# A change to a kernel

A Trainium2 kernel in raw Bass for eight cores. Each change is traced through the code before it is run; then its result is given, and at the end why.

## The inputs

The reference program's inputs, by name, type and shape, before any split over the cores:

~~~text
x: float32 [1, 1024, 128]
ctx_1024: float32 [1, 6404, 128]
g_xattn: float32 [2]
g_ffn: float32 [2]
L0_xattn_Wq: float32 [128, 128]
L0_xattn_Wk: float32 [128, 128]
L0_xattn_Wv: float32 [128, 128]
L0_xattn_gru_wih: float32 [384, 128]
L0_xattn_gru_whh: float32 [384, 128]
L0_xattn_gru_bih: float32 [384]
L0_xattn_gru_bhh: float32 [384]
L0_xattn_slot_norm_w: float32 [128]
L0_xattn_input_norm_w: float32 [128]
L0_ffn_centroids: float32 [64, 128]
L0_ffn_expert_biases: float32 [64]
L0_ffn_Ws_up: float32 [128, 64]
L0_ffn_Ws_down: float32 [64, 128]
L0_ffn_W_up: float32 [64, 128, 64]
L0_ffn_W_down: float32 [64, 64, 128]
L1_xattn_Wq: float32 [128, 1024]
L1_xattn_Wkv: float32 [128, 2048]
L1_xattn_Wo: float32 [1024, 128]
L1_xattn_ln_g: float32 [128]
L1_xattn_ln_b: float32 [128]
L1_ffn_w_router: float32 [128, 8]
L1_ffn_w_gating: float32 [128, 8]
L1_ffn_w_gate: float32 [8, 128, 512]
L1_ffn_w_up: float32 [8, 128, 512]
L1_ffn_w_down: float32 [8, 512, 128]
~~~

## The kernel

This version passes the check below. Parts that the changes do not touch are left out, as marked.

~~~python
import math
import concourse.bass as bass
from concourse import mybir
from contextlib import ExitStack
FP32 = mybir.dt.float32
BF16 = mybir.dt.bfloat16
FP16 = mybir.dt.float16
ALU = mybir.AluOpType
ACT = mybir.ActivationFunctionType
AX = mybir.AxisListType
NCORES = 8
P = 128
D = 128
T = 1024
TT = T // P
TO = T // NCORES
M = 6404
FULL = M // P
TAIL = M - FULL * P
UT = -(-M // P)
# ... lines 21 to 23 left out
INNER = HEADS * DH
# ... lines 25 to 28 left out
VAL_SCALE = float(2 ** 20)
SLOT_EPS = 1e-6
# ... lines 31 to 33 left out
CPE = F1 // P
CH1 = E1 * CPE
assert TO == P and T == INNER and CPE == GT
C_WIN, C_WSLOT, C_BIR, C_BIZ, C_BIN, C_BHR, C_BHZ, C_BHN, C_LNG, C_LNB = range(10)
def top(ap):
    return ap.bitcast(BF16).rearrange("p (n b) -> p b n", b=2)[:, 1, :]
def half(h):
    return slice(512 * h, 512 * h + 512)
def tile(i):
    return slice(P * i, P * i + P)
def keep_awake(k, pe, bank, n):
    for _ in range(n):
        pe.matmul(k.ps[:, bank, :], k.zero_h[:, 0:P], k.zero_h[:, :], start=True, stop=True)
class Chain:
    def __init__(self, eng, sem, base=0):
        self.eng, self.sem, self.n = eng, sem, base
    def __call__(self, ins):
        self.n = self.n + 1
        ins.then_inc(self.sem, 1)
        self.eng.wait_ge(self.sem, self.n)
class Core:
# ... lines 55 to 58 left out
    def sem(self, name):
        return self.ctx.enter_context(self.nc.semaphore(name))
def build(nc, a, out):
    with ExitStack() as stack:
        k = Core(nc, stack)
        k.x = k.sb("x_rows", [P, TT, D])
        k.cols = k.sb("cols_sb", [P, 10])
# ... lines 66 to 77 left out
        k.zbias_neg = k.sb("gru_z_bias_less", [P, 1])
# ... lines 79 to 82 left out
        k.n_t = k.sb("ctx_ln_t", [P, UT, 2, P], FP16)
# ... lines 84 to 87 left out
        k.norm_sems = [k.sem(f"own_norm_{n}") for n in ("root", "row", "turned", "ready", "dve")]
        k.ps = stack.enter_context(nc.psum_tensor("ps", [P, 8, 512], FP32))
        k.ld_x, k.ld_small, k.ld_slot_w, k.ld_w0, k.ld_join = (k.sem(f"ld_{n}") for n in ("x", "small", "slot_w", "w0", "join"))
        with ExitStack() as l0:
            k.slots = k.sb("slots_t", [P, T], FP32, l0)
# ... lines 93 to 96 left out
            k.pth = k.sb("ctx_rms_t_hi", [P, UT * P], FP16, l0)
            k.ptl = k.sb("ctx_rms_t_lo", [P, UT * P], FP16, l0)
# ... lines 99 to 103 left out
            with ExitStack() as at:
                slot_attention(k, at, q)
        with ExitStack() as rest:
            k.w1 = k.sb("ffn1_w", [P, CH1, 3 * P], FP32, rest)
            k.ld_w1 = k.sem("ld_w1")
# ... lines 109 to 115 left out
R = 4
class SlotQueries:
    def __init__(self, k, scope):
        self.k = k
        self.qh, self.ql = (k.sb(n, [P, T], FP16, scope) for n in ("slot_qh", "slot_ql"))
        self.e = k.sb("slot_exps", [P, R, T], FP32, scope)
        self.el = k.sb("slot_exps_lo", [P, R, T], FP16, scope)
        self.t = [self.e[:, n, :] for n in range(R)] + [
            self.el[:, n:n + 2, :].rearrange("p a n -> p (a n)").bitcast(FP32) for n in range(0, R, 2)]
        self.slots_ready, self.sq, self.q_ps, self.ss, self.log, self.root, self.scaled, self.high, self.low = (
            k.sem(f"sq_{n}") for n in ("slots", "sq", "q_ps", "ss", "log", "root", "scaled", "high", "low"))
    def products(self, pe, it, h, q_bank):
        pe.wait_ge(self.slots_ready, 2 * it + h + 1)
        pe.matmul(self.k.ps[:, q_bank, :], self.k.wqk[:, :], self.k.slots[:, half(h)], start=True, stop=True).then_inc(self.q_ps, 1)
    def mean_squares(self, pe, it, h, ss_bank):
        pe.wait_ge(self.sq, 2 * it + h - 1)
        pe.matmul(self.k.ps[:, ss_bank, :], self.k.mean_w[:, :], self.t[0][:, half(h)], start=True, stop=True).then_inc(self.ss, 1)
    def square(self, act, it, h):
        act.wait_ge(self.slots_ready, 2 * it + h + 1)
        act.activation(self.t[0][:, half(h)], self.k.slots[:, half(h)], ACT.Square).then_inc(self.sq, 1)
    def roots(self, act, it, ss_banks):
# ... lines 137 to 143 stand in the diff
        n = 2 * it + h - 1
        dve.wait_ge(self.root, n)
        dve.wait_ge(self.q_ps, n)
        dve.scalar_tensor_tensor(out=self.t[3][:, half(h)], in0=self.k.ps[:, q_bank, :], scalar=self.k.win_s[:, :],
                                 in1=self.t[2][:, half(h)], op0=ALU.mult, op1=ALU.mult).then_inc(self.scaled, 1)
    def highs(self, act, it):
        for h in range(2):
            act.wait_ge(self.scaled, 2 * it + h - 1)
            act.activation(self.qh[:, half(h)], self.t[3][:, half(h)], ACT.Copy).then_inc(self.high, 1)
    def lows(self, dve, it):
        for h in range(2):
            dve.wait_ge(self.high, 2 * it + h - 1)
            dve.tensor_tensor(self.ql[:, half(h)], self.t[3][:, half(h)], self.qh[:, half(h)], ALU.subtract).then_inc(self.low, 1)
def prologue(k, scope, a, q):
    nc, ps = k.nc, k.ps
# ... lines 159 to 162 left out
    x_st = k.sb("n0_stats", [P, TT, 6], FP32, scope)
    x_mv = k.sb("n0_mv", [P, TT, 2], FP32, scope)
    x_sc = k.sb("n0_scale", [P, 2, TT], FP32, scope)
    x_rt = k.sb("n0_root", [P, 2, TT], FP32, scope)
    x_ms = k.sb("n0_mean_squares", [P, TT], FP32, scope)
    x_rs = k.sb("n0_rms_scale", [P, 3, TT], FP32, scope)
# ... lines 169 to 177 left out
    xr = free[:, 5 * INNER:5 * INNER + TT * D].rearrange("p (i d) -> p i d", d=D)
    wvo_sum = k.sb("wvo_sum", [P, D], FP32, scope)
    bias_b = wqv_t[:, 0:TO]
    k.ld_ctx = [k.sem(f"ld_ctx{c}") for c in range(len(CHUNKS))]
    consts, ident_ready, x_stats, x_aggr, x_root, x_scaled, x_ready, x_turned, ms_ready, xr_scaled, xr_ready, xr_turned, xr_copied, q_ps, q_high, d_ch, p_ch = (
        k.sem(n) for n in ("consts", "ident", "x_stats", "x_aggr", "x_root", "x_scaled", "x_ready", "x_turned", "ms_ready", "xr_scaled", "xr_ready", "xr_turned", "xr_copied",
                         "pro_q_ps", "pro_q_high", "pro_dve", "pro_pool"))
    w_turned, wt_ready, w_ps, w_copied = (k.sem(f"sw_{n}") for n in ("turned", "wt", "ps", "copied"))
    stats_done, aggr_done, mask_ready, msq_ready, roots_done, scaled, p_act, p_pool, p_turned, pth_done, ptl_done = (
        k.sem(f"c_{n}") for n in ("stats", "aggr", "mask", "msq", "roots", "scaled", "p_act", "p_pool", "turned", "pth", "ptl"))
    win_ready = k.sem("win_ready")
    vo_ps, vo_done, qk_ps, qk_done, sum_ps, sum_done, bias_ready = (
        k.sem(f"join_{n}") for n in ("vo_ps", "vo", "qk_ps", "qk", "sum_ps", "sum", "bias"))
    groups = [[(g, min(g + GT, hi)) for g in range(lo, hi, GT)] for lo, hi in CHUNKS]
    flat = [g for chunk in groups for g in chunk]
    first = [sum(len(g) for g in groups[:c]) for c in range(len(CHUNKS) + 1)]
    NB = 4
    X_BANK, WT_BANK, W_BANK, XR_BANK, Q_BANK, SUM_BANK = 4, 6, 7, 6, 4, 6
    JOIN = {"vo": (6, 6), "qk": (4, 4)}
    small = ((k.cols, "cols"), (k.gates, "gates"), (k.cent, "cent_t"), (k.bias_e, "bias_e"), (k.rout, "rout_w"))
    LASTC = len(CHUNKS) - 1
    def joined(which, r):
        return [(odd, slice(DH * odd, DH * odd + DH), JOIN[which][r] + odd) for odd in range(2)]
# ... lines 201 to 204 left out
    with nc.Block() as block:
        @block.sync
        def _(sp):
            sp.dma_start(k.x[:, :, :], a["x"].rearrange("(i p) d -> p i d", p=P)).then_inc(k.ld_x, 16)
            body = a["ctx"][0, 0:FULL * P, :].rearrange("(p j) d -> p j d", j=FULL)
            for c, (lo, hi) in enumerate(CHUNKS):
# ... lines 211 to 221 left out
        def _(pool):
# ... lines 223 to 230 left out
            for c, (lo, hi) in enumerate(CHUNKS):
# ... lines 232 to 235 left out
                if c == 0:
                    pool.wait_ge(xr_scaled, 1)
                    for i in range(TT):
                        pool.tensor_scalar(xr[:, i, :], k.x[:, i, :], x_rs[:, 1, i:i + 1], x_rs[:, 2, i:i + 1],
                                           ALU.mult, ALU.add).then_inc(xr_ready, 1)
        @block.vector
        def _(dve):
# ... lines 243 to 246 left out
            dve.memset(k.eps6[:, :], SLOT_EPS).then_inc(consts, 1)
# ... lines 248 to 265 left out
            def stats(c):
# ... lines 267 to 276 left out
                dve.scalar_tensor_tensor(out=msq[:, 0, lo:hi], in0=msq[:, 0, lo:hi], scalar=1e-6, in1=mv[:, lo:hi, 1],
                                         op0=ALU.add, op1=ALU.add).then_inc(msq_ready, 1)
                dve.memset(k.rows[:, lo:hi, D], VAL_SCALE)
            def scales(c):
# ... lines 281 to 286 left out
                dve.tensor_scalar(rms_v[:, lo:hi], recips[:, 0, lo:hi], VAL_SCALE, None, ALU.mult).then_inc(scaled, 1)
# ... lines 288 to 290 left out
                ins = dve.tensor_scalar(k.lnm[:, lo:hi], k.lnm[:, lo:hi], -1.0, 1.0, ALU.mult, ALU.add)
# ... lines 292 to 295 left out
            def lows(c):
                for n in range(first[c], first[c + 1]):
                    lo, hi = flat[n]
                    at = slice(lo * P, hi * P)
                    dve.wait_ge(pth_done, n + 1)
                    dve.scalar_tensor_tensor(out=k.ptl[:, at], in0=ps[:, n % NB, 0:(hi - lo) * P], scalar=1.0 / VAL_SCALE,
                                             in1=k.pth[:, at], op0=ALU.mult, op1=ALU.subtract).then_inc(ptl_done, 1)
# ... lines 303 to 311 left out
            dve.tensor_scalar(k.win_s[:, :], k.cols[:, C_WIN:C_WIN + 1], SLOT_SCALE, None, ALU.mult).then_inc(win_ready, 1)
# ... lines 313 to 321 left out
            for h in range(2):
                dve.wait_ge(q_high, h + 1)
                dve.scalar_tensor_tensor(out=q.ql[:, half(h)], in0=ps[:, Q_BANK + h, :], scalar=k.win_s[:, :],
                                         in1=q.qh[:, half(h)], op0=ALU.mult, op1=ALU.subtract).then_inc(q.low, 1)
# ... lines 326 to 328 left out
        def _(pe):
            def turn(c):
                for n in range(first[c], first[c + 1]):
# ... lines 332 to 338 left out
                    for j in range(lo, hi):
                        ins = pe.transpose(ps[:, n % NB, tile(j - lo)], k.rows[:, j, 0:D], k.ident[:, :])
                    ins.then_inc(p_turned, 1)
            def join(which, lhs, rhs, r, done):
                for s in range(INNER // P // 2):
                    c = r * (INNER // P // 2) + s
                    for odd, at, b in joined(which, r):
                        ins = pe.matmul(ps[:, b, tile(s)], lhs[at, c, :], rhs[at, c, :], start=True, stop=True)
                ins.then_inc(done, 1)
            pe.wait_ge(ident_ready, 1)
            for h in range(2):
                for i in range(4 * h, 4 * h + 4):
                    pe.wait_ge(x_ready, i + 1)
                    ins = pe.transpose(ps[:, X_BANK + h, tile(i - 4 * h)], xn[:, i, :], k.ident[:, :])
                ins.then_inc(x_turned, 1)
# ... lines 354 to 362 left out
            for h in range(2):
                for i in range(4 * h, 4 * h + 4):
                    pe.wait_ge(xr_ready, i + 1)
                    ins = pe.transpose(ps[:, XR_BANK + h, tile(i - 4 * h)], xr[:, i, :], k.ident[:, :])
                ins.then_inc(xr_turned, 1)
            turn(1)
            pe.wait_ge(q.slots_ready, 2)
            for h in range(2):
                pe.wait_ge(xr_copied, h + 1)
                pe.matmul(ps[:, Q_BANK + h, :], k.wqk[:, :], q.t[0][:, half(h)], start=True, stop=True).then_inc(q_ps, 1)
# ... lines 373 to 377 left out
            pe.wait_ge(q.low, 2)
# ... lines 379 to 381 left out
            for c in range(INNER // P):
                ins = pe.matmul(ps[:, SUM_BANK, 0:D], wv_t[:, c, :], wo[:, c, :], start=c == 0, stop=c == INNER // P - 1)
            ins.then_inc(sum_ps, 1)
# ... lines 385 to 390 left out
        def _(act):
            act.preload_act_table(ACT.Sqrt)
            act.wait_ge(consts, 1)
            act.wait_ge(x_aggr, TT)
            act.activation(x_rt[:, 0, :], x_mv[:, :, 1], ACT.Sqrt, bias=k.eps5[:, :]).then_inc(x_root, 1)
            act.wait_ge(x_scaled, 1)
            for i in range(TT):
                act.activation(xn[:, i, :], k.x[:, i, :], ACT.Identity, bias=x_sc[:, 1, i:i + 1],
                               scale=x_sc[:, 0, i:i + 1]).then_inc(x_ready, 1)
            act.wait_ge(ms_ready, 1)
            act.activation(x_rt[:, 1, :], x_ms[:, :], ACT.Sqrt, bias=k.eps6[:, :]).then_inc(x_root, 1)
# ... lines 402 to 405 left out
            def rows(c):
                lo, hi = CHUNKS[c]
                act.wait_ge(scaled, c + 1)
                for j in range(lo, hi):
                    if not on_pool(j):
                        act.activation(k.rows[:, j, 0:D], k.rows[:, j, 0:D], ACT.Copy, scale=rms_v[:, j:j + 1]).then_inc(p_act, 1)
            def highs(c):
                for n in range(first[c], first[c + 1]):
                    lo, hi = flat[n]
                    act.wait_ge(p_turned, n + 1)
                    act.activation(k.pth[:, lo * P:hi * P], ps[:, n % NB, 0:(hi - lo) * P], ACT.Copy,
                                   scale=1.0 / VAL_SCALE).then_inc(pth_done, 1)
            def copy_joined(which, m, r, done, copied, **scale):
                act.wait_ge(done, r + 1)
                for odd, _, b in joined(which, r):
                    act.activation(heads_of(m, r, odd), ps[:, b, :].rearrange("p (s d) -> p s d", d=D), ACT.Copy,
                                   **scale).then_inc(copied, 1)
# ... lines 423 to 427 left out
            for h in range(2):
                act.wait_ge(x_turned, h + 1)
                act.activation(k.slots[:, half(h)], ps[:, X_BANK + h, :], ACT.Copy).then_inc(q.slots_ready, 1)
# ... lines 431 to 434 left out
            act.activation(k.wqk[:, :], ps[:, W_BANK, 0:D], ACT.Copy, scale=k.cols[:, C_WSLOT:C_WSLOT + 1]).then_inc(w_copied, 1)
# ... lines 436 to 438 left out
            act.activation(k.wvi[:, :], ps[:, W_BANK, 0:3 * D], ACT.Copy, scale=k.cols[:, C_WIN:C_WIN + 1]).then_inc(w_copied, 1)
            highs(0)
            for h in range(2):
                act.wait_ge(xr_turned, h + 1)
                act.activation(q.t[0][:, half(h)], ps[:, XR_BANK + h, :], ACT.Copy).then_inc(xr_copied, 1)
# ... lines 444 to 447 left out
            for h in range(2):
                act.wait_ge(q_ps, h + 1)
                act.activation(q.qh[:, half(h)], ps[:, Q_BANK + h, :], ACT.Copy, scale=k.win_s[:, :]).then_inc(q_high, 1)
            copy_joined("vo", k.wvo, 0, vo_ps, vo_done, scale=k.cols[:, C_LNG:C_LNG + 1])
# ... lines 452 to 454 left out
            act.preload_act_table(ACT.Exp)
            copy_joined("vo", k.wvo, 1, vo_ps, vo_done, scale=k.cols[:, C_LNG:C_LNG + 1])
# ... lines 457 to 460 left out
            copy_sum(1, k.o_const)
def slot_attention(k, scope, sq):
    nc, ps, slots = k.nc, k.ps, k.slots
    wvi = k.wvi
    whh = [k.slot_w[:, D * (6 + n):D * (7 + n)] for n in range(3)]
    qh, ql, e, el, t, slots_ready = sq.qh, sq.ql, sq.e, sq.el, sq.t, sq.slots_ready
    LEAD = 3
    CUT, LAST_CUT = 192, 608
    def cut(j):
        return CUT if j < UT - 2 else LAST_CUT
    mx, nb, sums, rec = (k.sb(f"slot_{n}", [P, R, 1], FP32, scope) for n in ("mx", "nb", "sums", "rec"))
    vh, vl = (k.sb(n, [P, R, D + 1], FP16, scope) for n in ("slot_vh", "slot_vl"))
    v32 = k.sb("slot_v32", [P, D + 1], FP32, scope)
    den = k.sb("slot_den", [P, 2, TT], FP32, scope)
# ... lines 475 to 481 stand in the diff
    u_dve, u_act, ut_ps, ut_sb, r_ps, z_ps, n_ps, r_ready, z_ready, zh_ready, rh_ready, n_ready, g_dve, own_turned = (
# ... lines 483 to 489 stand in the diff
    LN_COUNT = (23, 23, UT - 46)
    LN_TILES = [{(8 if it == LAST else 2) * n: sum(LN_COUNT[:it]) + n for n in range(LN_COUNT[it])} for it in range(NITER)]
    def own_only(it):
        return it == LAST
    def tiles(it):
        return range(1 if own_only(it) else TT)
    def halves(it):
# ... lines 497 to 504 stand in the diff
        return (0, 2, 6) if own_only(it) else (0, 2)
    def pair(it, j):
        return score_banks(it)[j % len(score_banks(it))]
    def ln_tile(it, j):
        return LN_TILES[it].get(j)
    def ln_bank(it):
        return 5 if own_only(it) else 7
    with nc.Block() as block:
        @block.tensor
        def _(pe):
            for it in range(NITER):
                n0, own = it * UT, own_only(it)
                if it:
                    sq.products(pe, it, 0, 2)
                    for h in range(2):
                        sq.mean_squares(pe, it, h, h)
                    sq.products(pe, it, 1, 3)
                def scores(j):
# ... lines 523 to 536 stand in the diff
                        if i == 0:
                            pe.wait_ge(vh_ready, n0 + j + 1)
                        pe.matmul(acc[i], top(e[:, q, tile(i)]), vh[:, q, :], start=False, stop=False, skip_group_check=True)
                    for i in tiles(it):
                        if i == 0:
                            pe.wait_ge(vl_ready, n0 + j + 1)
                        pe.matmul(acc[i], top(e[:, q, tile(i)]), vl[:, q, :], start=False, stop=False, skip_group_check=True)
                    for i in tiles(it):
                        if i == 0 and own:
                            pe.wait_ge(el_dve if j % 2 else el_pool, j // 2 + 1)
                        elif i == 0:
                            pe.wait_ge(el_ready, n0 + j + 1)
                        ins = pe.matmul(acc[i], el[:, q, tile(i)], vh[:, q, :], start=False, stop=False, skip_group_check=True)
                    ins.then_inc(pv_done, 1)
                def turn_ln(n):
# ... lines 552 to 554 left out
                    if n >= 1:
                        pe.wait_ge(nt_done, n)
                    pe.matmul(ps[:, ln_bank(it), 0:P], k.n_rows[:, n, 0, :], k.ident_h[:, :], start=True, stop=True)
                    pe.matmul(ps[:, ln_bank(it), P:2 * P], k.n_rows[:, n, 1, :], k.ident_h[:, :], start=True, stop=True).then_inc(nt_ps, 1)
                for n in [i % (1 if own else 3) for i in range(AWAKE if it else 3)]:
                    pe.matmul(ps[:, ACC + n, :], k.zero_h[:, 0:P], k.zero_h[:, :], start=True, stop=False, skip_group_check=True)
                width = halves(it)[0].stop
                def gate(bank, n, h, of_slots, first, stop):
                    lhs, rhs = (whh[n], slots) if of_slots else (wvi[:, n * D:n * D + D], t[4])
                    return pe.matmul(ps[:, bank + h, 0:width], lhs, rhs[:, halves(it)[h]], start=first, stop=stop)
                def early_gates(j):
                    if j in GATES_BESIDE:
                        bank, n = GATES_BESIDE[j]
                        pe.wait_ge(exp_done, n0 + j + 1)
                        for h in range(len(halves(it))):
                            gate(bank, n, h, True, True, False)
                for j in range(LEAD):
                    scores(j)
                if own:
                    for j in range(UT + 1):
                        if j + LEAD < UT:
                            scores(j + LEAD)
                        if j >= 1:
                            early_gates(j - 1)
                            values(j - 1)
                        turn_ln(ln_tile(it, j - 3))
                        if j >= UT - AWAKE_LAST:
                            pe.wait_ge(nt_done, UT)
                            keep_awake(k, pe, ln_bank(it), 1 if j + LEAD < UT else 3 if j < UT else AWAKE_LAST)
# ... lines 584 to 611 stand in the diff
        def _(act):
# ... lines 613 to 619 stand in the diff
                    sq.highs(act, it)
                def turned_ln(n):
                    if n is None:
                        return
                    act.wait_ge(nt_ps, n + 1)
                    act.activation(k.n_t[:, n, :, :], ps[:, ln_bank(it), 0:2 * P].rearrange("p (a n) -> p a n", a=2),
                                   ACT.Copy).then_inc(nt_done, 1)
                def ln_high(n):
                    if n is not None:
                        act.activation(k.n_rows[:, n, 0, :], k.rows[:, n, 0:D], ACT.Identity, bias=k.lnm[:, n:n + 1],
                                       scale=k.lnr[:, n:n + 1]).then_inc(nh_ready, 1)
                def exps(j):
                    b = pair(it, j)
                    act.wait_ge(nb_ready, n0 + j + 1)
                    if j >= R:
                        act.wait_ge(pv_done, n0 + j - R + 1)
                    act.activation(e[:, j % R, :].rearrange("p (h n) -> p h n", h=2), ps[:, b:b + 2, :],
                                   ACT.Exp, bias=nb[:, j % R, :], accum_out=sums[:, j % R, :]).then_inc(exp_done, 1)
                def rows_high(j):
                    act.wait_ge(rec_ready, n0 + j + 1)
                    act.activation(vh[:, j % R, :], k.rows[:, j, :], ACT.Copy, scale=rec[:, j % R, :]).then_inc(vh_ready, 1)
                if own:
# ... lines 642 to 644 left out
                        if j >= 1:
                            rows_high(j - 1)
                        turned_ln(ln_tile(it, j - 6))
                        ln_high(ln_tile(it, j))
                else:
                    for j in range(UT):
                        exps(j)
                        rows_high(j)
                        turned_ln(ln_tile(it, j - 4))
                        ln_high(ln_tile(it, j))
                act.preload_act_table(ACT.Sigmoid)
                if it == 0:
                    act.activation(k.tg[:, :], k.gates[:, :], ACT.Tanh)
                r, z, hn_r, n_t, u_t, z_not = t
                g0, width = gates_before(it), halves(it)[0].stop
# ... lines 660 to 670 stand in the diff
                    act.activation(u_t[:, at], ps[:, GN + h, 0:width], ACT.Copy).then_inc(ut_sb, 1)
                for h, at in enumerate(halves(it)):
                    act.wait_ge(r_ps, g0 + h + 1)
                    act.activation(r[:, at], ps[:, GR + h, 0:width], ACT.Sigmoid, bias=k.bsum[:, 0:1]).then_inc(r_ready, 1)
                    if h:
# ... lines 676 to 682 stand in the diff
        def _(pool):
            for it in range(NITER):
                n0, own = it * UT, own_only(it)
                def ln_low(n):
                    if n is None:
                        return
                    if n >= 1:
                        pool.wait_ge(nl_ready, n)
                    pool.tensor_scalar(n32[:, :], k.rows[:, n, 0:D], k.lnr[:, n:n + 1], k.lnm[:, n:n + 1],
                                       ALU.mult, ALU.add).then_inc(n32_ready, 1)
                    pool.wait_ge(n32_ready, n + 1)
                    pool.wait_ge(nh_ready, n + 1)
                    pool.tensor_tensor(k.n_rows[:, n, 1, :], n32[:, :], k.n_rows[:, n, 0, :], ALU.subtract).then_inc(nl_ready, 1)
                for j in range(UT):
                    q = j % R
                    if own:
                        if j >= R:
                            pool.wait_ge(pv_done, n0 + j - R + 1)
                        if j % 2 == 0:
                            pool.wait_ge(exp_done, n0 + j + 1)
                            pool.tensor_tensor(el[:, q, 0:TO], e[:, q, 0:TO], top(e[:, q, 0:TO]), ALU.subtract).then_inc(el_pool, 1)
                        if j:
                            pool.wait_ge(vl_ready, n0 + j)
                        pool.wait_ge(rec_ready, n0 + j + 1)
                        pool.tensor_scalar(v32[:, :], k.rows[:, j, :], rec[:, q, :], None, ALU.mult).then_inc(v32_ready, 1)
                        pool.wait_ge(v32_ready, j + 1)
                        pool.wait_ge(vh_ready, n0 + j + 1)
                        pool.tensor_tensor(vl[:, q, :], v32[:, :], vh[:, q, :], ALU.subtract).then_inc(vl_ready, 1)
                        ln_low(ln_tile(it, j))
                        continue
                    pool.wait_ge(exp_done, n0 + j + 1)
                    if j >= R:
                        pool.wait_ge(pv_done, n0 + j - R + 1)
                    at = slice(cut(j), T)
                    pool.tensor_tensor(el[:, q, at], e[:, q, at], top(e[:, q, at]), ALU.subtract).then_inc(el_ready, 1)
# ... lines 718 to 724 stand in the diff
            for it in range(NITER):
                n0, own = it * UT, own_only(it)
                if it:
                    for h in range(2):
                        sq.scale(dve, it, h, 2 + h)
                    sq.lows(dve, it)
                def shift(j):
                    q, b = j % R, pair(it, j)
                    dve.wait_ge(s_ready, n0 + j + 1)
                    m_chain(dve.tensor_reduce(mx[:, q, :], ps[:, b:b + 2, :], AX.XY, ALU.max))
                    if j >= R:
                        dve.wait_ge(exp_done, n0 + j - R + 1)
                    dve.tensor_scalar(nb[:, q, :], mx[:, q, :], -1.0, LIFT, ALU.mult, ALU.add).then_inc(nb_ready, 1)
                def scaled(j):
                    q = j % R
                    dve.wait_ge(exp_done, n0 + j + 1)
                    if j >= R:
                        dve.wait_ge(pv_done, n0 + j - R + 1)
                    dve.reciprocal(rec[:, q, :], sums[:, q, :]).then_inc(rec_ready, 1)
                    if own:
                        if j % 2:
                            dve.tensor_tensor(el[:, q, 0:TO], e[:, q, 0:TO], top(e[:, q, 0:TO]), ALU.subtract).then_inc(el_dve, 1)
                        return
                    at = slice(0, cut(j))
                    dve.tensor_tensor(el[:, q, at], e[:, q, at], top(e[:, q, at]), ALU.subtract)
                    dve.wait_ge(rec_ready, n0 + j + 1)
                    dve.wait_ge(vh_ready, n0 + j + 1)
                    dve.scalar_tensor_tensor(out=vl[:, q, :], in0=k.rows[:, j, :], scalar=rec[:, q, :],
                                             in1=vh[:, q, :], op0=ALU.mult, op1=ALU.subtract).then_inc(vl_ready, 1)
                ahead = 2 if own else 1
                for j in range(ahead):
                    shift(j)
                for j in range(UT):
                    if own:
                        scaled(j)
                    if j + ahead < UT:
# ... lines 761 to 791 stand in the diff
class OwnNorm:
    CHAINED = 4
    def __init__(self, k, scope, use):
        self.k, self.use = k, use
        self.xn = k.sb(f"n{use}_rows", [P, D], FP32, scope)
        self.st = k.sb(f"n{use}_st", [P, 6], FP32, scope)
        self.mv = k.sb(f"n{use}_mv", [P, 2], FP32, scope)
        self.sc = k.sb(f"n{use}_sc", [P, 2], FP32, scope)
        self.root = k.sb(f"n{use}_root", [P, 1], FP32, scope)
        self.root_ready, self.row_ready, self.turned, self.ready, self.d_ch = k.norm_sems
    def vector(self, dve):
        chain, k, mv, sc = Chain(dve, self.d_ch, self.CHAINED * (self.use - 1)), self.k, self.mv, self.sc
        chain(dve.bn_stats(self.st[:, :], k.x[:, 0, :]))
        chain(dve.bn_aggr(mv[:, :], self.st[:, :]))
        dve.wait_ge(self.root_ready, self.use)
        chain(dve.reciprocal(sc[:, 0:1], self.root[:, :]))
        chain(dve.scalar_tensor_tensor(out=sc[:, 1:2], in0=mv[:, 0:1], scalar=-1.0, in1=sc[:, 0:1], op0=ALU.mult, op1=ALU.mult))
        dve.tensor_scalar(self.xn[:, :], k.x[:, 0, :], sc[:, 0:1], sc[:, 1:2], ALU.mult, ALU.add).then_inc(self.row_ready, 1)
    AWAKE = 9
    def tensor(self, pe, bank):
        keep_awake(self.k, pe, bank, self.AWAKE)
        pe.wait_ge(self.row_ready, self.use)
        pe.transpose(self.k.ps[:, bank, 0:TO], self.xn[:, :], self.k.ident[:, :]).then_inc(self.turned, 1)
    def scalar(self, act, bank, after=ACT.Exp):
        act.wait_ge(self.d_ch, self.CHAINED * (self.use - 1) + 2)
        act.activation(self.root[:, :], self.mv[:, 1:2], ACT.Sqrt, bias=self.k.eps5[:, :]).then_inc(self.root_ready, 1)
        act.preload_act_table(after)
        act.wait_ge(self.turned, self.use)
        act.activation(self.k.xo_t[:, :], self.k.ps[:, bank, 0:TO], ACT.Copy).then_inc(self.ready, 1)
class FirstExperts:
    UP, TURN, Y = 0, 4, 6
    AHEAD = 4
    def __init__(self, k, scope):
# ... lines 825 to 828 left out
        self.up_ready, self.in_ready, self.h_ready, self.turned, self.ht_ready, self.down_done, self.cw_ready = (
            k.sem(f"f0_{n}") for n in ("up", "in", "h", "turned", "ht", "down", "cw"))
    def cols(self, g):
        return slice(0, len(self.groups[g]) * P)
    def up(self, pe, g):
# ... lines 834 to 836 left out
        out = self.k.ps[:, self.UP + g % self.AHEAD, self.cols(g)].rearrange("p (c n) -> p c n", n=P)
        pe.matmul(out, self.k.xo_t[:, :], self.k.w0[:, cs[0]:cs[-1] + 1, 0:P], start=True, stop=True).then_inc(self.up_ready, 1)
    def turn(self, pe, g):
# ... lines 840 to 842 left out
        for s, _ in enumerate(self.groups[g]):
            ins = pe.transpose(self.k.ps[:, self.TURN + g % 2, tile(s)], self.h[:, g % 2, tile(s)], self.k.ident[:, :])
        ins.then_inc(self.turned, 1)
    def down(self, pe, g):
        pe.wait_ge(self.ht_ready, g + 1)
        for s, c in enumerate(self.groups[g]):
            ins = pe.matmul(self.k.ps[:, self.Y, 0:D], self.ht[:, g % 2, tile(s)], self.k.w0[:, c, P:2 * P],
                            start=c == 0, stop=c == CH0 - 1)
        ins.then_inc(self.down_done, 1)
# ... lines 852 to 862 left out
    def scalar(self, act):
        ps, n = self.k.ps, len(self.groups)
        def inner(g):
# ... lines 866 to 868 left out
            act.activation(self.inner[:, g % 2, self.cols(g)], ps[:, self.UP + g % self.AHEAD, self.cols(g)], ACT.Silu).then_inc(self.in_ready, 1)
        def turned(g):
# ... lines 871 to 873 left out
            act.activation(self.ht[:, g % 2, self.cols(g)], ps[:, self.TURN + g % 2, self.cols(g)], ACT.Copy).then_inc(self.ht_ready, 1)
# ... lines 875 to 879 left out
    def vector(self, dve):
        for g, cs in enumerate(self.groups):
# ... lines 882 to 889 left out
def first_ffn(k, scope, a):
    nc, ps = k.nc, k.ps
# ... lines 892 to 896 left out
    aff_ready, e_ready, zero, d_ch = (k.sem(f"top_{n}") for n in ("aff", "exp", "zero", "dve"))
    NORM_BANK, AFF_BANK = 6, 7
    aff = ps[:, AFF_BANK, 0:E0]
    with nc.Block() as block:
# ... lines 901 to 914 left out
        def _(act):
            norm.scalar(act, NORM_BANK, ACT.Silu)
            act.wait_ge(d_ch, 1)
            act.activation(sig[:, :], aff, ACT.Tanh, scale=0.5).then_inc(e_ready, 1)
# ... lines 919 to 939 left out
class SecondExperts:
    GATE, UP, Y = 0, 2, 4
    def __init__(self, k, scope):
# ... lines 943 to 945 left out
        self.up_ready, self.in_ready, self.h_ready, self.down_done, self.summed, self.cw_ready = (
            k.sem(f"f1_{n}") for n in ("up", "in", "h", "down", "summed", "cw"))
    def up(self, pe, e):
# ... lines 949 to 951 left out
        for m, bank in enumerate((self.GATE, self.UP)):
            for s in range(CPE):
                ins = pe.matmul(k.ps[:, bank + e % 2, tile(s)], k.w1[:, CPE * e + s, tile(m)], k.xo_t[:, :], start=True, stop=True)
            ins.then_inc(self.up_ready, 1)
    def down(self, pe, e):
# ... lines 957 to 960 left out
        for s in range(CPE):
            ins = pe.matmul(k.ps[:, self.Y + e % 2, 0:D], self.h[:, e % 2, tile(s)], k.w1[:, CPE * e + s, tile(2)],
                            start=s == 0, stop=s == CPE - 1)
        ins.then_inc(self.down_done, 1)
# ... lines 965 to 977 left out
    def vector(self, dve):
# ... lines 979 to 985 left out
        def summed(e):
# ... lines 987 to 991 left out
            return dve.scalar_tensor_tensor(out=k.x[:, 0, :], in0=k.ps[:, self.Y + e % 2, 0:D], scalar=self.cw[:, e:e + 1],
                                            in1=k.x[:, 0, :], op0=ALU.mult, op1=ALU.add).then_inc(self.summed, 1)
# ... lines 994 to 999 left out
    nc, ps = k.nc, k.ps
# ... lines 1001 to 1051 left out
def cross_attention(k, scope):
    nc, ps = k.nc, k.ps
# ... lines 1054 to 1062 left out
    qh, ql = (k.sb(n, [P, 2, 512], FP16, scope) for n in ("q_shifted_hi", "q_shifted_lo"))
    e = k.sb("x_exps", [P, R, 512], FP32, scope)
    el = k.sb("x_exps_lo", [P, R, 512], FP16, scope)
# ... lines 1066 to 1074 left out
    SUM_STEP, SUM_HEADS = 3, 2
    DVE_EVERY = 4
    AWAKE, AWAKE_SUMS, AWAKE_END = 5, 4, 9
    def width(n):
# ... lines 1079 to 1104 left out
    s_ready, exp_done, pool_low, dve_low, pv_done = (k.sem(f"x_{n}") for n in ("s", "exp", "pool_low", "dve_low", "pv"))
    side_ready, side_free, kz_ready, qh_ready, ql_ready, o_copied, o_done, y_ch, d_ch = (
        k.sem(f"x_{n}") for n in ("side_ready", "side_free", "kz", "qh", "ql", "o_copied", "o_done", "y", "dve"))
    NORM_BANK, Q_BANK = 7, 0
    with nc.Block() as block:
        @block.tensor
        def _(pe):
            norm.tensor(pe, NORM_BANK)
            pe.wait_ge(norm.ready, norm.use)
            def queries(n):
                for i, h in enumerate(HEAD_GROUPS[n]):
                    ins = pe.matmul(ps[:, Q_BANK + n, tile(i)], k.wqk_h[:, h, :], k.xo_t[:, :], start=True, stop=True)
                ins.then_inc(qk_ps, 1)
            queries(0)
            def side(use):
# ... lines 1120 to 1123 left out
                if kind == "max":
# ... lines 1125 to 1127 left out
                    ins = pe.matmul(o[:, 0:(hi - lo) * P].rearrange("p (t n) -> p t n", n=P), q, k.n_t[:, lo:hi, 0, :],
                                    start=True, stop=True)
                    if g == G - 1:
                        at = (hi - lo) * P
                        ins = pe.matmul(o[:, at:at + TAIL], q, k.n_t[:, FULL, 0, P - TAIL:P], start=True, stop=True)
                elif kind == "shift":
                    pe.wait_ge(kz_ready, n + 1)
                    for i, h in enumerate(HEAD_GROUPS[n]):
                        ins = pe.matmul(o[:, tile(i)], kz[:, h, :], k.ident_h[:, :], start=True, stop=True)
                else:
                    pe.wait_ge(o_copied, n + 1)
                    for i, h in enumerate(heads_of_sum(n, m)):
                        ins = pe.matmul(o[:, (D + 1) * i:(D + 1) * (i + 1)], o_sum[:, tile(SUM_HEADS * m + i)],
# ... lines 1141 to 1152 left out
            def values(u):
                n, j = divmod(u, UT)
                q, w = u % R, width(n)
                if j == 0 and n >= 2:
                    pe.wait_ge(o_copied, n - 1)
                o, eh = ps[:, ACC + n % 2, 0:w], top(e[:, q, 0:w])
                pe.wait_ge(exp_done, u + 1)
                pe.matmul(o, k.n_rows[:, j, 0, :], eh, start=j == 0, stop=False)
                pe.matmul(o, k.n_rows[:, j, 1, :], eh, start=False, stop=False)
                pe.wait_ge(dve_low if is_dve(u) else pool_low, lows_till(u))
                pe.matmul(o, k.n_rows[:, j, 0, :], el[:, q, 0:w], start=False, stop=j == UT - 1).then_inc(pv_done, 1)
# ... lines 1164 to 1185 left out
        def _(act):
# ... lines 1187 to 1191 left out
            def high(n):
# ... lines 1193 to 1223 left out
        def _(dve):
# ... lines 1225 to 1258 left out
            def low(n):
# ... lines 1260 to 1326 left out
~~~

## The check

Each version is built for the chip and then run in the instruction-level simulator with its race detector on. The run must end, and the outputs must be finite and agree with the reference within bounds. A version can fail by a data race, a semaphore race, a deadlock, NaN or inf, wrong values, a read of memory that it has not written, or a refusal by the build. The simulator fills memory that was never written with NaN and refuses most reads of bytes that still belong to an earlier tile. The race detector takes semaphore waits and drains, with what follows from them, as order. Queue order serves between TensorE's matmuls and transposes, except in the row-tile case below; on another engine it does not order a compute instruction's write after an earlier compute instruction's read, whatever the distance. It also counts as data races, when nothing orders them, two engines on one PSUM bank and 32-partition quadrant, reads included; two matmuls from different row tiles of one tiling mode into one bank and quadrant; and two Pool instructions in which different Q7 cores both read or both write the same 16 partitions, the cores being counted from each operand's start partition. A wait on an engine's compute instruction covers its earlier compute instructions. Most reads of SBUF or PSUM bytes last written under another tensor's name are refused, padding included.

## Change 1, to the kernel above

~~~diff
--- before.py
+++ after.py
@@ -137,7 +137,6 @@
         for h in range(2):
             act.wait_ge(self.ss, 2 * it + h - 1)
             act.activation(self.t[1][:, half(h)], self.k.ps[:, ss_banks[h], :], ACT.Ln, bias=self.k.eps6[:, :]).then_inc(self.log, 1)
-        for h in range(2):
             act.wait_ge(self.log, 2 * it + h - 1)
             act.activation(self.t[2][:, half(h)], self.t[1][:, half(h)], ACT.Exp, scale=-0.5).then_inc(self.root, 1)
     def scale(self, dve, it, h, q_bank):
@@ -475,7 +474,7 @@
     n32 = k.sb("ctx_ln_f32", [P, D], FP32, scope)
     s_ready, nb_ready, exp_done, el_ready, rec_ready, vh_ready, vl_ready, pv_done, m_dve, v32_ready = (
         k.sem(f"sm_{n}") for n in ("s", "nb", "exp", "el", "rec", "vh", "vl", "pv", "dve", "v32"))
-    den_ready = k.sem("sg_den")
+    den_ready, zn_ready, nz_ready, acc_done, gh_ps = (k.sem(f"sg_{n}") for n in ("den", "zn", "nz", "acc", "gh_ps"))
     el_dve, el_pool = k.sem("sm_el_dve"), k.sem("sm_el_pool")
     n32_ready, nh_ready, nl_ready, nt_ps, nt_done = (
         k.sem(f"cn_{n}") for n in ("n32", "nh", "nl", "nt_ps", "nt_done"))
@@ -483,7 +482,7 @@
         k.sem(f"sg_{n}") for n in ("u_dve", "u_act", "ut_ps", "ut_sb", "r_ps", "z_ps", "n_ps", "r", "z", "zh", "rh", "n", "dve", "own_turned"))
     ACC = 4
     acc = [ps[:, ACC + i // 3, (D + 1) * (i % 3):(D + 1) * (i % 3) + D + 1] for i in range(TT)]
-    AWAKE, AWAKE_GATES, AWAKE_LAST = 18, 10, 5
+    AWAKE, AWAKE_GATES, AWAKE_LAST = 9, 10, 5
     GR, GZ, GN, GH = 0, 2, 4, 6
     GATES_BESIDE = {UT - 2: (GZ, 1), UT - 1: (GR, 0)}
     LAST = NITER - 1
@@ -497,8 +496,11 @@
         return [slice(0, TO)] if own_only(it) else [half(0), half(1)]
     def gates_before(it):
         return 2 * it
+    def dens_before(it):
+        return 3 * it
     def u_on_act(i):
         return i // 3 == 1
+    LAST_OF_BANK = (2, 5, 7)
     def u_before(it, on_act):
         return it * sum(u_on_act(i) == on_act for i in range(TT))
     def score_banks(it):
@@ -523,14 +525,37 @@
                     held = len(score_banks(it))
                     if j >= held:
                         pe.wait_ge(exp_done, n0 + j - held + 1)
+                    if j == 0 and it:
+                        for h in range(2):
+                            pe.wait_ge(sq.high, 2 * it + h - 1)
+                            o = ps[:, pair(it, j) + h, :]
+                            pe.matmul(o, k.pth[:, tile(j)], qh[:, half(h)], start=True, stop=False)
+                            pe.matmul(o, k.ptl[:, tile(j)], qh[:, half(h)], start=False, stop=False)
+                        for h in range(2):
+                            pe.wait_ge(sq.low, 2 * it + h + 1)
+                            ins = pe.matmul(ps[:, pair(it, j) + h, :], k.pth[:, tile(j)], ql[:, half(h)], start=False, stop=True)
+                        ins.then_inc(s_ready, 1)
+                        return
                     for h in range(2):
                         if j == 0:
-                            pe.wait_ge(sq.low, it * 2 + h + 1)
+                            pe.wait_ge(sq.low, h + 1)
                         o = ps[:, pair(it, j) + h, :]
                         pe.matmul(o, k.pth[:, tile(j)], qh[:, half(h)], start=True, stop=False)
                         pe.matmul(o, k.pth[:, tile(j)], ql[:, half(h)], start=False, stop=False)
                         ins = pe.matmul(o, k.ptl[:, tile(j)], qh[:, half(h)], start=False, stop=True)
                     ins.then_inc(s_ready, 1)
+                def last_values():
+                    j, q = UT - 1, (UT - 1) % R
+                    pe.wait_ge(vh_ready, n0 + j + 1)
+                    pe.wait_ge(vl_ready, n0 + j + 1)
+                    pe.wait_ge(el_ready, n0 + j + 1)
+                    for i in range(TT):
+                        pe.matmul(acc[i], top(e[:, q, tile(i)]), vh[:, q, :], start=False, stop=False, skip_group_check=True)
+                        pe.matmul(acc[i], top(e[:, q, tile(i)]), vl[:, q, :], start=False, stop=False, skip_group_check=True)
+                        ins = pe.matmul(acc[i], el[:, q, tile(i)], vh[:, q, :], start=False, stop=False, skip_group_check=True)
+                        if i in LAST_OF_BANK:
+                            ins.then_inc(acc_done, 1)
+                    pe.sem_inc(pv_done, 1)
                 def values(j):
                     q = j % R
                     for i in tiles(it):
@@ -584,28 +609,36 @@
                 else:
                     for j in range(UT):
                         early_gates(j)
-                        values(j)
+                        if j == UT - 1:
+                            last_values()
+                        else:
+                            values(j)
                         if j + LEAD < UT:
                             scores(j + LEAD)
                         turn_ln(ln_tile(it, j - 1))
-                    pe.wait_ge(nt_done, sum(LN_COUNT[:it + 1]))
-                    gate(GH, 2, 1, True, True, True)
                 for i in tiles(it):
-                    by_act = sum(u_on_act(m) for m in range(max(i + 1, 3 if i < 4 else 6)))
-                    pe.wait_ge(u_dve, u_before(it, False) + (1 if own else max(i + 1, 3 if i < 4 else 6) - by_act))
-                    if by_act and not own:
+                    copied = 1 if own else max(i + 1, 3 if i < 4 else 6)
+                    by_act = 0 if own else sum(u_on_act(m) for m in range(copied))
+                    pe.wait_ge(u_dve, u_before(it, False) + copied - by_act)
+                    if by_act:
                         pe.wait_ge(u_act, u_before(it, True) + by_act)
                     ins = pe.transpose(ps[:, GN + i // 4, tile(i % 4)], t[3][:, tile(i)], k.ident[:, :])
                     if i % 4 == 3 or own:
                         ins.then_inc(ut_ps, 1)
-                gate(GH, 2, 0, True, True, True)
+                if own:
+                    gate(GH, 2, 0, True, True, True)
+                else:
+                    pe.wait_ge(nt_done, sum(LN_COUNT[:it + 1]))
+                    gate(GH, 2, 1, True, True, True)
                 for h in range(len(halves(it))):
                     pe.wait_ge(ut_sb, gates_before(it) + h + 1)
                     gate(GR, 0, h, False, False, True).then_inc(r_ps, 1)
+                    if h == 0 and not own:
+                        gate(GH, 2, 0, True, True, True).then_inc(gh_ps, 1)
                     gate(GZ, 1, h, False, False, True).then_inc(z_ps, 1)
                     gate(GN, 2, h, False, True, True).then_inc(n_ps, 1)
-                pe.wait_ge(r_ready, gates_before(it) + 1)
-                keep_awake(k, pe, GR, AWAKE_GATES)
+                pe.wait_ge(z_ready, gates_before(it) + 1)
+                keep_awake(k, pe, GZ, AWAKE_GATES)
             pe.wait_ge(slots_ready, 2 * NITER + 1)
             pe.transpose(ps[:, 0, 0:P], slots[:, 0:TO], k.ident[:, :]).then_inc(own_turned, 1)
         @block.scalar
@@ -613,7 +646,7 @@
             for it in range(NITER):
                 n0, own = it * UT, own_only(it)
                 if it:
-                    act.preload_act_table(ACT.Ln)
+                    act.preload_act_table_set("natural_log_exp_and_others")
                     for h in range(2):
                         sq.square(act, it, h)
                     sq.roots(act, it, (0, 1))
@@ -660,11 +693,11 @@
                 last = len(halves(it)) - 1
                 def new(h, at):
                     act.wait_ge(rh_ready, g0 + h + 1)
-                    act.activation(n_t[:, at], hn_r[:, at], ACT.Tanh, bias=k.cols[:, C_BIN:C_BIN + 1]).then_inc(n_ready, 1)
+                    act.activation(ps[:, GR + h, 0:width], hn_r[:, at], ACT.Tanh, bias=k.cols[:, C_BIN:C_BIN + 1]).then_inc(n_ready, 1)
                 if not own:
-                    act.wait_ge(den_ready, it + 1)
                     for i in tiles(it):
                         if u_on_act(i):
+                            act.wait_ge(den_ready, dens_before(it) + i // 3 + 1)
                             act.activation(n_t[:, tile(i)], acc[i][:, 0:D], ACT.Copy, scale=den[:, 1, i:i + 1]).then_inc(u_act, 1)
                 for h, at in enumerate(halves(it)):
                     act.wait_ge(ut_ps, g0 + h + 1)
@@ -676,7 +709,6 @@
                         new(h - 1, halves(it)[h - 1])
                     act.wait_ge(z_ps, g0 + h + 1)
                     act.activation(z[:, at], ps[:, GZ + h, 0:width], ACT.Sigmoid, bias=k.bsum[:, 1:2]).then_inc(z_ready, 1)
-                    act.activation(z_not[:, at], ps[:, GZ + h, 0:width], ACT.Sigmoid, bias=k.zbias_neg[:, :], scale=-1.0)
                 new(last, halves(it)[last])
             act.preload_act_table(ACT.Sqrt)
         @block.gpsimd
@@ -718,7 +750,8 @@
                     ln_low(ln_tile(it, j))
                 for h, at in enumerate(halves(it)):
                     pool.wait_ge(z_ready, gates_before(it) + h + 1)
-                    pool.tensor_tensor(t[1][:, at], t[1][:, at], slots[:, at], ALU.mult).then_inc(zh_ready, 1)
+                    pool.tensor_scalar(t[5][:, at], t[1][:, at], -1.0, 1.0, ALU.mult, ALU.add).then_inc(zn_ready, 1)
+                    pool.tensor_tensor(t[3][:, at], t[1][:, at], slots[:, at], ALU.mult).then_inc(zh_ready, 1)
         @block.vector
         def _(dve):
             m_chain, g_chain = Chain(dve, m_dve), Chain(dve, g_dve)
@@ -761,31 +794,55 @@
                         shift(j + ahead)
                     if not own:
                         scaled(j)
-                r, zh, hn_r, n_t, u_t, z_not = t
+                r, z, hn_r, zh, u_t, z_not = t
+                n_t = zh
                 g0, width = gates_before(it), halves(it)[0].stop
-                dve.wait_ge(pv_done, n0 + UT)
-                for n in range(1 if own else 3):
+                def denominators(n):
+                    if own:
+                        dve.wait_ge(pv_done, n0 + UT)
+                    else:
+                        dve.wait_ge(acc_done, 3 * it + n + 1)
                     m = min(3, len(tiles(it)) - 3 * n)
+                    of = slice(3 * n, 3 * n + m)
                     sums_n = ps[:, ACC + n, 0:m * (D + 1)].rearrange("p (i d) -> p i d", d=D + 1)[:, :, D]
-                    ins = dve.tensor_scalar(den[:, 0, 3 * n:3 * n + m], sums_n, SLOT_EPS * VAL_SCALE, None, ALU.add)
-                g_chain(ins)
-                dve.reciprocal(den[:, 1, 0:len(tiles(it))], den[:, 0, 0:len(tiles(it))]).then_inc(den_ready, 1)
-                dve.wait_ge(den_ready, it + 1)
-                for i in tiles(it):
-                    if own or not u_on_act(i):
+                    g_chain(dve.tensor_scalar(den[:, 0, of], sums_n, SLOT_EPS * VAL_SCALE, None, ALU.add))
+                    dve.reciprocal(den[:, 1, of], den[:, 0, of]).then_inc(den_ready, 1)
+                def averages(n):
+                    dve.wait_ge(den_ready, dens_before(it) + n + 1)
+                    for i in range(3 * n, min(3 * n + 3, len(tiles(it)))):
                         dve.tensor_scalar(n_t[:, tile(i)], acc[i][:, 0:D], den[:, 1, i:i + 1], None, ALU.mult).then_inc(u_dve, 1)
+                denominators(0)
+                if not own:
+                    denominators(1)
+                averages(0)
+                if not own:
+                    denominators(2)
+                    averages(2)
+                def less_z(h):
+                    dve.wait_ge(n_ready, g0 + h + 1)
+                    dve.wait_ge(zn_ready, g0 + h + 1)
+                    n = ps[:, GR + h, 0:width]
+                    dve.tensor_tensor(n, n, z_not[:, halves(it)[h]], ALU.mult).then_inc(nz_ready, 1)
+                def new_slots(h):
+                    dve.wait_ge(nz_ready, g0 + h + 1)
+                    dve.wait_ge(zh_ready, g0 + h + 1)
+                    at = halves(it)[h]
+                    dve.tensor_tensor(slots[:, at], ps[:, GR + h, 0:width], zh[:, at], ALU.add).then_inc(slots_ready, 1)
                 for h, at in enumerate(halves(it)):
                     dve.wait_ge(r_ready, g0 + h + 1)
+                    if not own:
+                        dve.wait_ge(gh_ps, it + 1)
                     g_chain(dve.scalar_tensor_tensor(out=hn_r[:, at], in0=ps[:, GH + h, 0:width],
                                                      scalar=k.cols[:, C_BHN:C_BHN + 1], in1=r[:, at],
                                                      op0=ALU.add, op1=ALU.mult))
+                    if h:
+                        less_z(h - 1)
                     dve.wait_ge(n_ps, g0 + h + 1)
                     dve.tensor_tensor(hn_r[:, at], ps[:, GN + h, 0:width], hn_r[:, at], ALU.add).then_inc(rh_ready, 1)
-                for h, at in enumerate(halves(it)):
-                    dve.wait_ge(n_ready, g0 + h + 1)
-                    g_chain(dve.tensor_tensor(hn_r[:, at], n_t[:, at], z_not[:, at], ALU.mult))
-                    dve.wait_ge(zh_ready, g0 + h + 1)
-                    dve.tensor_tensor(slots[:, at], hn_r[:, at], zh[:, at], ALU.add).then_inc(slots_ready, 1)
+                    if h:
+                        new_slots(h - 1)
+                less_z(len(halves(it)) - 1)
+                new_slots(len(halves(it)) - 1)
             dve.wait_ge(own_turned, 1)
             dve.scalar_tensor_tensor(out=k.x[:, 0, :], in0=ps[:, 0, 0:P], scalar=k.tg[:, 0:1], in1=k.x[:, 0, :],
                                      op0=ALU.mult, op1=ALU.add)
~~~

### Trace

1. Hunks in order.
- `roots`: Ln and Exp share one loop per half (t[1], t[2], log, root).
- Semaphores zn_ready, nz_ready, acc_done and gh_ps are added. AWAKE goes 18→9. `dens_before` is 3*it, and LAST_OF_BANK is added.
- `scores(0)` for it>0 is reordered with sq.high and sq.low waits.
- `last_values` adds acc_done incs and `pe.sem_inc(pv_done, 1)`.
- GH gates move; keep_awake goes from GR to GZ.
- ACT preloads a named set, writes tanh into bank GR+h, and z_not is gone.
- Pool writes 1−z to t[5] and z·slots to t[3].
- DVE splits the denominators per bank and interleaves the new slots.

2. `roots`. For it=1, h=0, ACT waits ss 1, runs Ln, waits log 1, runs Exp. Then ss 2, log 2. Can Ln overwrite t[1] while Pool still reads z? Both squares precede it on ACT, and the second waited slots_ready 4. `new_slots` waited zh_ready for each half, which covers both Pool reads. Square, Ln and Exp can share the named set; the Trainium skill puts exp and ln in natural_log_exp_and_others and cheap fillers in every set.

3. `scores(0)`, it=1. sq.high receives 2 incs per iteration from it=1, so the waits are 1 and 2. sq.low has 2 from the prologue, so the waits 3 and 4 are right; at it=0 `h + 1` gives 1 and 2. Banks 0 and 1 held mean squares that ACT read in Ln. The highs come after all of `roots` on ACT, so high 1 covers both reads. The two open groups lie in different banks. Banks 2 and 3, read by DVE's scale, are written in scores(1), after low 4. s_ready still gets one inc.

4. Zero matmuls. With AWAKE 9, i % 3 still covers banks 4, 5 and 6. For it=1 they follow mean_squares(1), whose sq wait rests on slots_ready 4, after every DVE read of GN and GH.

5. `last_values`. UT = 51 (FULL 50, TAIL 4), so j=50 and q=2. PE waits vh, vl and el at n0+51; DVE's part of el precedes vl_ready. Incs occur at i = 2, 5, 7, the ends of banks 4, 5 and 6. DVE reads bank 4 while PE writes bank 5, so no bank is shared. `averages(0)` writes t[3], which is e slot 3, last used by tile 47. PE finished with it before tile 50, and the reads that made el for tile 47 precede PE's waits.

6. Does `pe.sem_inc(pv_done, 1)` make a false completion? The Trainium skill (PSUM page) says a sequencer increment is not a completion signal. So which wait needs it? In a full iteration the highest pv_done wait is n0+50−4+1 = n0+47, from ACT, Pool and DVE. DVE's old n0+UT wait now applies only to own, whose `values` uses a real `then_inc`. The next lowest wait is n0+52, which needs the following values(0).

7. Could the early increment meet a wait for n0+47 out of turn? ACT passed that wait before exp 50, hence before vh_ready 51. Pool passed it before el_ready 51, and DVE before vl_ready 51. PE waits all three before sem_inc. Incs 48 to 50 may still be in flight, but no wait names them, and n0+52 takes the whole sum. Closed.

8. Denominators. DVE order is den 0, den 1, averages 0, den 2, averages 2. den_ready is 3 per full iteration, so own needs 2·3+1 = 7 and gets it. ACT waits 3it+2 for tiles 3..5, after DVE's chained read of bank 5. n=2 gives m=2 and columns 6:8.

9. Transposes. i=0: copied 3, by_act 0, u_dve base+3. i=3: u_dve+3, u_act+1. i=4: u_dve+3, u_act+3, and bank 5 is free, since DVE's den 1 read precedes averages(0). i=7: u_dve+5, u_act+3. Production per iteration is 5 and 3. Own wants u_dve 11 = 10+1.

10. GH. Bank 7's gate waits nt_done, so ACT's reads of the turned rows are over. Bank 6's gate comes after i=7's u_dve wait, covering averages(2). gh_ps is on the later gate, and TensorE completes in order, so both are covered by `dve.wait_ge(gh_ps, it + 1)`. Own has no inc and no wait; its gate precedes r_ps.

11. Tanh into GR. ACT read bank GR+h for r; rh_ready from DVE follows r_ready, so the overwrite is ordered. The data is fp32, legal in PSUM. `less_z` has one PSUM input and one SBUF input, and so has `new_slots`. PE no longer touches GR: keep_awake writes bank 2 after z_ready g0+1, ACT's only read of it. The next PE write of bank 0 is mean_squares(0), behind square 0 and slots_ready 2it+1, hence behind new_slots(0). Bank 1 is the same with half 1. The final transpose waits 7 = 2+2+2+1.

12. Pool. t[5] is el slots 2 and 3, read by PE before the gates; t[3] was read by the transposes. z_ps comes after both in PE order, and z_ready after that. Pool only reads t[1] now. Start partitions are equal, so each core keeps its rows. `less_z` waits zn_ready and `new_slots` waits zh_ready.

13. Deadlock order for two halves. ACT: r0, z0, r1, tanh0, z1, tanh1. DVE: hn0, rh 1, then r 2, less_z(0) on n_ready 1, n_ps 2, rh 2, new_slots(0), less_z(1), new_slots(1). tanh0 needs only rh 1, and tanh1 needs rh 2, issued before less_z(1). No cycle. In own the one half runs hn, rh, less_z, new_slots, with counts g0+1 = 5.

14. Does new_slots(0) overwrite slots half 0 under a reader? gate(GH,2,0) is covered by gh_ps, Pool by zh_ready, and the early gates are earlier. Next, ACT's exp of tile 3 overwrites t[3]: nb_ready comes after `lows` on DVE. The tile 2 slot (t[2]) is read by tanh before n_ready, and by DVE's scale before `lows`.

15. Values: n·(1−z)+z·h is the same blend, and z_not equals 1−sigmoid within rounding. Riskiest are the sequencer increment, closed by the three n0+51 waits in `last_values`, and GR reuse, closed by rh_ready and slots_ready. No fault was found, so a pass is expected; a detector stricter about `sem_inc` is the remaining doubt.

Verdict before the run: it passes the check (chance of passing: 82 in 100).

### Result

The version passed the check. It also gave the right result on a Trainium2 chip.

## Why change 1 passed

A near version failed with a data race:

~~~text
PsumBankConflict: PSUM bank conflict (core 0): Activation READ(ps) and the earlier DVE READ(ps) both use PSUM bank 4, partitions 0-31, and nothing orders them: the earlier instruction is DVE instruction #450 and engine Activation is only synchronized with DVE instructions through #448.
[cut]
~~~

From that version to this one (the hunks that bear on the fault; 4 others are left out):

~~~diff
--- before.py
+++ after.py
@@ -500,5 +500,5 @@
         return 3 * it
     def u_on_act(i):
-        return i % 2 == 1
+        return i // 3 == 1
     LAST_OF_BANK = (2, 5, 7)
     def u_before(it, on_act):
@@ -808,8 +808,15 @@
                     g_chain(dve.tensor_scalar(den[:, 0, of], sums_n, SLOT_EPS * VAL_SCALE, None, ALU.add))
                     dve.reciprocal(den[:, 1, of], den[:, 0, of]).then_inc(den_ready, 1)
+                def averages(n):
                     dve.wait_ge(den_ready, dens_before(it) + n + 1)
-                    for i in range(3 * n, 3 * n + m):
-                        if own or not u_on_act(i):
-                            dve.tensor_scalar(n_t[:, tile(i)], acc[i][:, 0:D], den[:, 1, i:i + 1], None, ALU.mult).then_inc(u_dve, 1)
+                    for i in range(3 * n, min(3 * n + 3, len(tiles(it)))):
+                        dve.tensor_scalar(n_t[:, tile(i)], acc[i][:, 0:D], den[:, 1, i:i + 1], None, ALU.mult).then_inc(u_dve, 1)
+                denominators(0)
+                if not own:
+                    denominators(1)
+                averages(0)
+                if not own:
+                    denominators(2)
+                    averages(2)
                 def less_z(h):
                     dve.wait_ge(n_ready, g0 + h + 1)
~~~

The easiest break is two engines reading one accumulator bank, since the detector counts reads against reads on a bank and quadrant. Here `return i // 3 == 1` gives ACT tiles 3 to 5, all of bank 5, and DVE tiles 0 to 2 and 6 to 7, banks 4 and 6. DVE also reads bank 5 for the denominators. That read is chained, its reciprocal is the second `den_ready` increment, and ACT waits for `dens_before(it) + i // 3 + 1`, so it comes first.

The near version had `return i % 2 == 1`. ACT's first tile was 1, in bank 4, and it waited only for the first `den_ready` count. DVE then issued averages of tiles 0 and 2 from bank 4 with no wait by ACT on them. The message says this: bank 4, both reads, ACT synchronized through #448 and the DVE read at #450. Likely #448 is the reciprocal and #450 one of the two averages from bank 4; the message does not say which.

The rule comes from the check and the message; the Trainium skill's PSUM page also measures ScalarE and VectorE reads colliding on one bank and quadrant.

`gh_ps` is also new in change 1: bank 6's gate increments it and DVE waits before reading GH. What its absence alone would give is not run.

The trace in hindsight. The forecast was right. Step 8 decided it, with the wait 3it+2 for tiles 3..5 behind DVE's chained read of bank 5; it did not state the split of banks by engine. Step 9 holds: the reason it gives for bank 5, "DVE's den 1 read precedes averages(0)", covers DVE, and the u_act+3 wait that it names for i=4 covers ACT's reads of tiles 3 to 5. Step 6 holds too: the next iteration's first `pv_done` wait, at its j=4, is n0+52 counted from the earlier n0, and own's final wait, its own n0+UT, rests on a real `then_inc`. The doubt over `sem_inc` is settled for the simulator and for the chip run reported.

To carry over. When evacuation of packed PSUM accumulators is split between ScalarE and VectorE, map each tile to its bank and check that no bank has unordered reads by both, the denominator reads included.
